# A change to a kernel

A Trainium2 kernel in raw Bass. Each change is traced through the code before it is run; then its result is given, and at the end why.

## The inputs

From the reference program:

~~~python
kernel_name = 'mk_recurrent_d2_jaxref_r8_f5b4fe'
~~~

The reference program's inputs, by name, type and shape:

~~~text
L0_attn_hidden_states: float32 [8, 256, 256]
L0_attn_Wq: float32 [3072, 256]
L0_attn_Wk: float32 [3072, 256]
L0_attn_Wv: float32 [2048, 256]
L0_attn_Wo: float32 [256, 2048]
L0_ffn_wq_gate: int32 [704, 256]
L0_ffn_s_gate: float32 [704]
L0_ffn_wq_up: int32 [704, 256]
L0_ffn_s_up: float32 [704]
L0_ffn_wq_down: int32 [256, 704]
L0_ffn_s_down: float32 [256]
L1_attn_w_qkv: float32 [768, 256]
L1_attn_q_norm_w: float32 [16]
L1_attn_k_norm_w: float32 [16]
L1_attn_w_proj: float32 [256, 256]
L1_attn_b_proj: float32 [256]
L1_ffn_router_w: float32 [8, 256]
L1_ffn_gate_w: float32 [8, 256, 176]
L1_ffn_up_w: float32 [8, 256, 176]
L1_ffn_down_w: float32 [8, 176, 256]
L1_ffn_s_gate_w: float32 [256, 352]
L1_ffn_s_gate_b: float32 [352]
L1_ffn_s_up_w: float32 [256, 352]
L1_ffn_s_up_b: float32 [352]
L1_ffn_s_down_w: float32 [352, 256]
L1_ffn_s_down_b: float32 [256]
~~~

## The kernel

This version passes the check below. Parts that the changes do not touch are left out, as marked.

~~~python
from contextlib import ExitStack
import math
import concourse.bass as bass
from concourse import mybir
F32 = mybir.dt.float32
F32R = mybir.dt.float32r
I32 = mybir.dt.int32
ALU = mybir.AluOpType
ACT = mybir.ActivationFunctionType
AX = mybir.AxisListType
P = 128
D = 256
# ... lines 13 to 16 left out
NSTEP = NTOK // STEP
# ... lines 18 to 23 left out
HT = 6
HREST = HID - (HT - 1) * P
H1, D1 = 16, 16
# ... lines 27 to 29 left out
MT = 14
# ... lines 31 to 34 left out
SCALE1 = D1 ** -0.5
# ... lines 36 to 38 left out
VHALF = VG * D1
# ... lines 40 to 45 left out
NST = NG * NSTEP
# ... lines 47 to 114 left out
def stage_first(nc, a, sh, s0, xn_dram, g_dram, wgu_dram, wd_dram, w1_dram, wp_dram):
    wg_in, wu_in, wd_in, scale_in, scale_rest_in, sd_in = (a[k] for k in ("wg", "wu", "wd", "scale", "scale_rest", "sd"))
    STEPS = (2, 3, 0, 1)
    L = HT * NSTEP
    NHID, NRAW, NSPLIT = 3, 4, 3
# ... lines 120 to 123 left out
    for i in range(len(PIECES)):
        PIECE_AT.setdefault(min(3 + i * 20 // len(PIECES), L - 2), []).append(i)
# ... lines 126 to 128 left out
    with ExitStack() as ctx:
# ... lines 130 to 147 left out
        U = [n.ps(f"up{i}") for i in range(2)]
# ... lines 149 to 170 left out
        with nc.Block() as block:
            @block.sync
            def _(sp):
# ... lines 174 to 218 left out
                for K in range(3, L):
# ... lines 220 to 242 left out
            def _(pool):
# ... lines 244 to 251 left out
                for K in range(L):
# ... lines 253 to 266 left out
            def _(act):
# ... lines 268 to 296 left out
                for K in range(L):
# ... lines 298 to 325 left out
            def _(dve):
# ... lines 327 to 390 left out
                for K in range(L):
                    si, k = divmod(K, HT)
                    dve.wait_ge(S["act_ready"], K + 1)
                    dve.scalar_tensor_tensor(out=act_g[:, K % 2, :], in0=U[K % 2][:, :], scalar=scale[:, k, 1:2],
# ... lines 395 to 419 left out
            def _(pe):
# ... lines 421 to 428 left out
                def up(K):
# ... lines 430 to 437 left out
                    for i, bank in ((0, G[K % 2]), (1, U[K % 2])):
# ... lines 439 to 463 left out
                for K in range(L):
# ... lines 465 to 470 left out
                down(L - 2)
                down(L - 1)
                keep_busy(pe, G[1], ones[:, 0:P], ones[:, :], 18)
def stage_attention0(nc, a, sh, s0, l1, xn_dram, g_dram, w1_dram, wp_dram, wgu_dram):
    UN = 2 * HG
    N = NST * UN
    NJ = 4
# ... lines 478 to 486 left out
        before = [(FIRST[u], own)] if 0 <= own < NST else []
        after = []
# ... lines 489 to 495 left out
    SLOTS = [(st, u) for st in range(-1, NST + 1) for u in range(UN if st < NST else 3)]
    ORDER = [job for slot in SLOTS for part in slot_jobs(*slot) for job in part]
# ... lines 498 to 522 left out
    with ExitStack() as ctx:
# ... lines 524 to 559 left out
        with nc.Block() as block:
# ... lines 561 to 643 left out
            def _(pool):
# ... lines 645 to 674 left out
                for st, u in SLOTS:
# ... lines 676 to 693 left out
            def _(act):
# ... lines 695 to 719 left out
                for st, u in SLOTS:
# ... lines 721 to 742 left out
            def _(dve):
# ... lines 744 to 802 left out
                for st, u in SLOTS:
# ... lines 804 to 840 left out
            def _(pe):
# ... lines 842 to 903 left out
                        if n >= 2:
                            pe.wait_ge(S["out_free"], n // 2)
                        pe.wait_ge(S["job_free"], JOB["v3", d] + 1)
                    for kc in range(2):
                        vv = [v[:, d % 2, s, 2 * bb + kc, h * DV:(h + 1) * DV] for s in range(2)]
                        pp = [pt[:, n % 2, s, kc * SEQ:(kc + 1) * SEQ] for s in range(2)]
                        i = product(pe, PO[:, bb * SEQ:(bb + 1) * SEQ], vv, pp, kc == 0, kc == 1)
                    i.then_inc(S["pv_done"], 1)
                def rest(bank, count):
                    keep_busy(pe, bank, sh.wh[:, W_O:W_O + P], sh.wh[:, W_O:W_O + 512], count)
                for st, u in SLOTS:
                    n = UN * st + u
                    first, second = slot_jobs(st, u)
                    if n == -1:
                        rest(PO, 8)
                    if 0 <= n + 1 < N:
                        scores(n + 1)
                    for job in first:
                        do_job(job)
                    if n == N - 1:
                        pe.wait_ge(S["exp_ready"], N - 1)
                        rest(PS[(N - 2) % 2], 7)
                    if 0 <= n < N:
                        turn(n)
                    if n == -2:
                        rest(PO, 8)
                    if n == N + 1:
                        rest(PS[(N - 2) % 2], 5)
                    for job in second:
                        do_job(job)
                    if 0 <= n - 1 < N:
                        values(n - 1)
                rest(PS[(N - 2) % 2], 9)
def stage_layer1(nc, sh, l1, wgu_dram, wd_dram, ct_dram, qs_dram, ks_dram, out):
    N = BATCH * H1
    L = MT * NSTEP
    NJ, NPS, NSTK, NGU, ND, NCB, NHID = 3, 1, 4, 3, 3, 3, 3
    PER_LOAD = 2
    SLOTS = range(-H1, N + 5)
    T, Q, V, S_, P_, LOG, CMB, GU, DH = 4, 12, 12, 4, 6, 20, 4, 12, 6
    COST = {"T": T, "Q0": Q, "Q1": Q, "V": V, "P0": P_, "P1": P_, "L": LOG, "C": CMB, "g": GU // 2, "G": GU // 2, "u": GU // 2, "U": GU // 2, "D0": DH, "D1": DH}
    UNIT, SLOT_GOAL, EARLY_GOAL = 10, 28.1, 18
    def X_AT(m):
        return (8, 9) if m == 0 else (8, 10)
    def attn_jobs(n):
        b, u = divmod(n, H1)
        jobs = []
        if b + 1 < BATCH and u in (0, 1, 5):
            jobs.append((("Q0", "Q1", None, None, None, "V")[u], b + 1))
        if u == 3 and b + 2 < BATCH:
            jobs.append(("T", b + 2))
        if u in (3, 4) and b >= 1:
            jobs.append((f"P{u - 3}", b - 1))
        if b + 1 < BATCH and u in X_AT(b + 1):
            jobs.append((f"X{X_AT(b + 1).index(u)}", b + 1))
        s, r = divmod(n + 12, 2 * H1)
        if r in (0, 7 if s == 0 else 5) and 0 <= s < NSTEP:
            jobs.append(("L" if r == 0 else "C", s))
        return jobs
    def cost(job):
        return COST[job[0]] if job[0] in COST else S_
    PIECES = [x for K in range(L + 2) for x in (("g", K), ("G", K), ("D0", K - 2), ("u", K), ("U", K), ("D1", K - 2))
              if x[1] >= 0 and not (K >= L and x[1] == K)]
    ITEMS, left, credit = {}, list(PIECES), 0.0
    for n in SLOTS:
        ITEMS[n] = attn_jobs(n)
        if n >= -12:
            credit += (SLOT_GOAL - UNIT if n >= 0 else EARLY_GOAL) - sum(cost(j) for j in ITEMS[n])
            if left and left[0][0] in "GU":
                credit -= cost(left[0])
                ITEMS[n] = [left.pop(0)] + ITEMS[n]
            while left and (credit >= cost(left[0]) / 2 or n == SLOTS[-1]):
                credit -= cost(left[0])
                ITEMS[n] = ITEMS[n] + [left.pop(0)]
    for s in range(NSTEP):
        items = ITEMS[2 * H1 * s - 12]
        first = items.index(("L", s))
        behind = [i for i, x in enumerate(items) if i > first and x[0][0] not in "Dgu"]
        last = behind[2] if len(behind) > 2 else len(items)
        items[first:last] = [("l", s)] + items[first + 1:last] + [("L", s)]
# ... lines 984 to 991 stand in the diff
    MERGE_AT = {max(n + 2, 2 * H1 * (s + 1) + 6) + 2 * i: (s, i) for n, s in SUM_AT.items() for i in range(4)}
    def halves(n):
        k = (len(ITEMS[n]) + 1) // 2
        return ITEMS[n][:k], ITEMS[n][k:]
    def step_of(K):
        return divmod(K, MT)
    def is_shared(K):
        return K % MT < NSH
    def routed_before(K):
        s, k = step_of(K)
        return s * ME + max(k - NSH, 0)
    def shared_before(K):
        s, k = step_of(K)
        return s * NSH + min(k, NSH)
    def experts(t):
        first, last = t * P // I1, (t * P + P - 1) // I1
        return [(e, max(e * I1 - t * P, 0), min((e + 1) * I1 - t * P, P)) for e in range(first, last + 1)]
    CB_COUNT, at = [], [0] * NCB
    for j in range(ME * NSTEP):
        at[j % NCB] += 16 * len(experts(j % ME))
        CB_COUNT.append(at[j % NCB])
    with ExitStack() as ctx:
        n_ = Names(nc, ctx, "l1_")
        x1, ident, w, wp, pt, wgu, xt = sh.x1, sh.ident, l1.w, l1.wp, l1.pt, l1.wgu, l1.xt
        s1 = n_.sb("s1", [P, 2, TT, D])
        xs = n_.sb("xs", [P, 2, 2, KC, STEP], F32R)
        qk, sqr = n_.sb("qk", [P, TB, 2 * D]), n_.sb("sqr", [P, TB, 2 * D])
        ss, rq, tq, three_halves = (n_.sb(s, [P, 4 * H1]) for s in ("ss", "rq", "tq", "three_halves"))
        tqk = n_.sb("tqk", [P, 2, 2, 2, SEQ], F32R)
        zq, sk = n_.sb("zq", [P, 2, NSTK, SEQ], F32R), n_.sb("sk", [P, NSTK, SEQ], F32R, shift=OFF)
        vc = n_.sb("vc", [P, 2, TB, H1, D1], F32R)
        vp = n_.sb("vp", [P, TB, VG, VBLK], F32R, shift=OFF)
        pr = n_.sb("pr", [P, 3, 2, SEQ])
        ot = n_.sb("ot", [P, 2, VB, SEQ], F32R, shift=OFF)
        ol, os = n_.sb("ol", [P, SEQ]), n_.sb("os", [P, VB, SEQ])
        nb, sm, ri = (n_.sb(s, [P, 3, 2]) for s in ("nb", "sm", "ri"))
        gt, ga = n_.sb("gt", [P, 2, STEP]), n_.sb("ga", [P, 2, STEP])
        gz = n_.sb("gz", [P, STEP])
        hid = n_.sb("hid", [P, NHID, 2, STEP], F32R, shift=OFF)
        wd = n_.sb("wd", [P, ND, 2, D], F32R)
        cb = n_.sb("cb", [P, NCB, STEP])
        lg, eq, oh, oh2 = (n_.sb(s, [P, TT, E]) for s in ("lg", "eq", "oh", "oh2"))
        m1 = n_.sb("m1", [P, TT])
        ct = n_.sb("ct", [E, STEP])
        y, yt = n_.sb("y", [P, 2, 2 * D]), n_.sb("yt", [P, 2, 2 * D])
        PJ = [n_.ps(f"job{i}") for i in range(NJ)]
        PS = [n_.ps(f"score{i}") for i in range(NPS)]
        PT = n_.ps("turn")
        PO = n_.ps("out")
        Y = [n_.ps(f"down{i}") for i in range(2)]
        job_free = [n_.sem(f"job_free{i}") for i in range(NJ)]
        gu_in = l1.gu_in
        zq_in, sk_in = ([n_.sem(f"{s}_in{i}") for i in range(NSTK // PER_LOAD)] for s in ("zq", "sk"))
        tqk_out = [n_.sem(f"tqk_out{i}") for i in range(2)]
        d_in, cb_in = ([n_.sem(f"{s}_in{i}") for i in range(3)] for s in ("d", "cb"))
        ct_stored = [n_.sem(f"ct_stored{i}") for i in range(2)]
        S = {s: n_.sem(s) for s in (
            "own", "consts", "zeroed", "vp_zeroed", "job_full", "xs_hi", "v_hi", "spread",
            "sq_ready", "ms_ready", "newton", "scaled", "weighted", "turned_hi",
            "score_full", "max_ready", "exp_ready", "sum_inv", "norm_ready", "turn_full", "turn_hi", "turn_free",
            "pv_done", "out_low", "out_free", "out_hi", "out_lo", "tanh_ready", "gate_done", "cmul", "hid_hi", "hid_lo", "down_done",
            "lg_exp", "cm_ready", "y_ready", "y_tanh", "y_act", "gated", "merged", "last_merged", "stored")}
        def wait_free(engine, item):
            i = JOB[item]
            engine.wait_ge(job_free[i % NJ], i // NJ + 1)
        def wait_full(engine, item):
            engine.wait_ge(S["job_full"], JOB[item] + 1)
        def stack_of(i):
            return i % (NSTK // PER_LOAD)
        def bank_of(item):
            return PJ[JOB[item] % NJ] if item in JOB else None
        def free_of(item):
            return job_free[JOB[item] % NJ]
        def tokens(m, t):
            at = (m % 2) * SEQ + t * P
            return slice(at, at + P)
        def wait_merged(engine, s):
            engine.wait_ge(S["merged"], 2 * s + 2)
        with nc.Block() as block:
            @block.sync
            def _(sp):
                def load_gu(K):
                    if K >= NGU:
                        sp.wait_ge(S["job_full"], JOB["U", K - NGU] + 1)
                    sp.dma_start(wgu[:, K % NGU].bitcast(F32), wgu_dram[K % MT]).then_inc(gu_in[K % NGU], 16)
                def load_d(K):
                    if K >= ND:
                        sp.wait_ge(S["down_done"], 2 * (K - ND) + 2)
                    sp.dma_start(wd[:, K % ND].bitcast(F32), wd_dram[K % MT]).then_inc(d_in[K % ND], 16)
                def store_combine(s):
                    wait_free(sp, ("C", s))
                    if s >= 2:
                        sp.wait_ge(S["cmul"], ME * (s - 1))
                    sp.dma_start(ct_dram[s % 2], ct[:, :]).then_inc(ct_stored[s % 2], 16)
                    sp.wait_ge(ct_stored[s % 2], 16 * (s // 2 + 1))
                def load_cb(K):
                    s, k = step_of(K)
                    j = routed_before(K)
                    if j >= NCB:
                        sp.wait_ge(S["cmul"], j - NCB + 1)
                    for e, lo, hi in experts(k - NSH):
                        sp.dma_start(cb[lo:hi, j % NCB, :], ct_dram[s % 2, e:e + 1, :].broadcast_to([hi - lo, STEP]))\
                          .then_inc(cb_in[j % NCB], 16)
                def store_stack(m, half):
                    wait_free(sp, (f"X{half}", m))
                    for low in range(2):
                        sp.dma_start(qs_dram[m % 2, half, :, :, low].rearrange("h d p n -> (h d) p n"), tqk[:, half, 0, low, :].bitcast(F32))                           .then_inc(tqk_out[half], 16)
                        sp.dma_start(ks_dram[m % 2, half, :, low].rearrange("h d p n -> h (d p) n"), tqk[:, half, 1, low, :].bitcast(F32))                           .then_inc(tqk_out[half], 16)
                def load_stack(i):
                    pair = i * PER_LOAD
                    m, p = divmod(pair, H1 // 2)
                    at = slice(pair % NSTK, pair % NSTK + PER_LOAD)
                    if p % 4 == 0:
                        sp.wait_ge(tqk_out[p // 4], 16 * 4 * (m + 1))
                    if pair >= NSTK:
                        sp.wait_ge(S["score_full"], 2 * (pair + PER_LOAD - NSTK))
                    half, j = divmod(p, 4)
                    for h in range(2):
                        own = qs_dram[m % 2, half, h, :, :, j:j + PER_LOAD].rearrange("d c p n -> (d c) (p n)")
                        sp.dma_start(zq[64 * h:64 * h + 64, h, at, :].bitcast(F32).rearrange("r p n -> r (p n)"),
                                      own.unsqueeze(0).broadcast_to([2, 2 * D1, PER_LOAD * SEQ])).then_inc(zq_in[stack_of(i)], 16)
                    own = ks_dram[m % 2, half, :, :, :, j:j + PER_LOAD].rearrange("h c d p n -> (h c d) (p n)")
                    sp.dma_start(sk[:, at, :].bitcast(F32).rearrange("r p n -> r (p n)"),
                                  own.unsqueeze(1).broadcast_to([4 * D1, 2, PER_LOAD * SEQ])).then_inc(sk_in[stack_of(i)], 16)
                def transfers(n):
                    m, u = n // H1 + 1, n % H1
                    if m < BATCH and u - 1 in X_AT(m):
                        store_stack(m, X_AT(m).index(u - 1))
                    if n % (2 * PER_LOAD) == 0 and 0 <= n // (2 * PER_LOAD) + 1 < N // (2 * PER_LOAD):
                        load_stack(n // (2 * PER_LOAD) + 1)
                def store(s):
                    for i in range(2):
                        if (s, i) == (NSTEP - 1, 1):
                            sp.wait_ge(S["last_merged"], 1)
                        else:
# ... lines 1127 to 1146 stand in the diff
            def _(pool):
                def pow_x(m):
                    pool.wait_ge(l1.ve_ready, m + 1)
                    pool.tensor_tensor(l1.rs[:, :], l1.ve[:, :], l1.mhalf[:, :], ALU.pow).then_inc(l1.rs_ready, 1)
                def root_rms(m, i):
                    if i == 0:
                        pool.wait_ge(S["ms_ready"], m + 1)
                    k = m * 12 + 4 * i
                    pool.tensor_tensor(tq[:, :], rq[:, :], rq[:, :], ALU.mult).then_inc(S["newton"], 1)
                    pool.wait_ge(S["newton"], k + 1)
                    pool.tensor_tensor(tq[:, :], tq[:, :], ss[:, :], ALU.mult).then_inc(S["newton"], 1)
                    pool.wait_ge(S["newton"], k + 2)
                    pool.tensor_tensor(tq[:, :], three_halves[:, :], tq[:, :], ALU.subtract).then_inc(S["newton"], 1)
                    pool.wait_ge(S["newton"], k + 3)
                    pool.tensor_tensor(rq[:, :], rq[:, :], tq[:, :], ALU.mult).then_inc(S["newton"], 1)
                    if i < 2:
                        pool.wait_ge(S["newton"], k + 4)
                def weigh(m):
                    pool.wait_ge(S["scaled"], m + 1)
                    pool.tensor_tensor(qk[:, :, 0:D], qk[:, :, 0:D], sh.nqk[:, :].unsqueeze(1).broadcast_to([P, TB, D]), ALU.mult)\
                        .then_inc(S["weighted"], 1)
                def spread(m, a):
                    if a == 0:
                        wait_free(pool, ("V", m))
                        pool.wait_ge(S["v_hi"], m + 1)
                    if m == 0 and a == 0:
                        pool.wait_ge(S["vp_zeroed"], 1)
                    if m >= 1:
                        pool.wait_ge(S["pv_done"], H1 * (m - 1) + 4 * a + 4)
                    for part in range(2):
                        to = vp[:, :, a, :].rearrange("p t (e w) -> p t e w", w=VSTRIDE)[:, :, :, part * VHALF:part * VHALF + D1]
                        i = pool.tensor_copy(to, vc[:, part, :, 4 * a:4 * a + 4, :])
                    i.then_inc(S["spread"], 1)
                def normalise(n):
                    pool.wait_ge(S["sum_inv"], n + 1)
                    e = pr[:, n % 3]
                    pool.tensor_tensor(e, e, ri[:, n % 3, :].unsqueeze(2).broadcast_to([P, 2, SEQ]), ALU.mult)\
                        .then_inc(S["norm_ready"], 1)
                def combine(K):
                    j = routed_before(K)
                    wait_free(pool, ("U", K))
                    pool.wait_ge(cb_in[j % NCB], CB_COUNT[j])
                    pool.tensor_tensor(ga[:, K % 2, :], ga[:, K % 2, :], cb[:, j % NCB, :], ALU.mult).then_inc(S["cmul"], 1)
                def hid_lo(K):
                    pool.wait_ge(S["hid_hi"], K + 1)
                    pool.tensor_tensor(hid[:, K % NHID, 1, :], ga[:, K % 2, :], hid[:, K % NHID, 0, :], ALU.subtract).then_inc(S["hid_lo"], 1)
                def gate_out(s, i):
                    yy = y[:, i, :].rearrange("p (t d) -> p t d", t=2)
                    pool.wait_ge(S["y_act"], 2 * s + i + 1)
                    wait_free(pool, ("P1", 2 * s + i))
                    pool.tensor_tensor(yy, yy, s1[:, s % 2, 2 * i:2 * i + 2, :], ALU.mult).then_inc(S["gated"], 1)
                def merge(s, i):
                    at = slice(s * TT + 2 * i, s * TT + 2 * i + 2)
                    yy = y[:, i, :].rearrange("p (t d) -> p t d", t=2)
                    pool.wait_ge(S["gated"], 2 * s + i + 1)
                    pool.tensor_tensor(x1[:, at, :], x1[:, at, :], yy, ALU.add).then_inc(S["merged"], 1)
                pool.memset(three_halves[:, :], 1.5).then_inc(S["consts"], 1)
                pool.wait_ge(S["consts"], 1)
                pool.wait_ge(l1.xn_ready, 2)
                pool.memset(vp[:, :, :, :].bitcast(F32), 0.0).then_inc(S["vp_zeroed"], 1)
                for n in SLOTS:
                    b, u = divmod(n, H1)
                    if b + 1 < BATCH:
                        if u in (3, 4, 5):
                            root_rms(b + 1, u - 3)
                        if u == 7:
                            weigh(b + 1)
                        if u in (6, 11, 15):
                            spread(b + 1, (u - 6 + 1) // 5)
                    if u == 2 and 0 <= b < BATCH:
                        spread(b, 3)
                    if u == 15 and 0 <= b + 1 and b + 3 < BATCH:
                        pow_x(b + 3)
                    if n in MERGE_AT and MERGE_AT[n][0] < NSTEP - 1:
                        s, i = MERGE_AT[n]
                        (merge if i % 2 else gate_out)(s, i // 2)
                    if 0 <= n + 1 < N:
                        normalise(n + 1)
                    for K in HID_AT[n]:
                        hid_lo(K)
# ... lines 1227 to 1232 left out
            def _(act):
                def job_out(item):
# ... lines 1235 to 1256 left out
                    elif name == "C":
# ... lines 1258 to 1299 left out
                def hid_hi(K):
                    if is_shared(K):
                        wait_free(act, ("U", K))
# ... lines 1303 to 1312 left out
                for n in SLOTS:
# ... lines 1314 to 1318 left out
                    if r == 1 and 0 <= s < NSTEP:
                        wait_free(act, ("L", s))
# ... lines 1321 to 1336 left out
            def _(dve):
# ... lines 1338 to 1350 left out
                def job_out(item):
# ... lines 1352 to 1381 left out
                    elif name == "L":
# ... lines 1383 to 1401 left out
                    elif name == "U":
# ... lines 1403 to 1410 left out
                def sum_squares(m):
                    dve.wait_ge(S["sq_ready"], (m + 1) * TB)
                    own(dve.tensor_reduce(ss[:, :].rearrange("p (g q) -> p g q", q=4), sqr[:, :, :].rearrange("p t (g d q) -> p (t g) q d", d=D1, q=4), AX.X, ALU.add))
                    own(dve.tensor_scalar(ss[:, :], ss[:, :], 0.5 / D1, RMS_EPS / 2, ALU.mult, ALU.add))
                    dve.tensor_scalar(rq[:, :].bitcast(I32), ss[:, :].bitcast(I32), -0.5, ROOT_BITS, ALU.mult, ALU.add)\
                       .then_inc(S["ms_ready"], 1)
                def scale_rows(m):
# ... lines 1418 to 1420 left out
                    dve.tensor_tensor(qk[:, :, :].rearrange("p t (g d q) -> p (t g) d q", d=D1, q=4),
                                      qk[:, :, :].rearrange("p t (g d q) -> p (t g) d q", d=D1, q=4),
                                      rq[:, :].rearrange("p (g q) -> p g q", q=4).unsqueeze(2).broadcast_to([P, 16, D1, 4]), ALU.mult).then_inc(S["scaled"], 1)
# ... lines 1424 to 1426 left out
                def routing(s, part):
# ... lines 1428 to 1443 left out
                    else:
# ... lines 1445 to 1447 left out
                        if s >= 1:
                            wait_full(dve, ("C", s - 1))
# ... lines 1450 to 1474 left out
                for n in SLOTS:
# ... lines 1476 to 1518 left out
                if SLOTS[-1] in SUM_AT:
                    y_act(SUM_AT[SLOTS[-1]])
# ... lines 1521 to 1527 left out
            def _(pe):
                def do_item(item):
                    name, m = item
                    if name[0] == "D":
# ... lines 1532 to 1534 left out
                        pe.wait_ge(d_in[m % ND], 16 * (m // ND + 1))
                        if k == 0 and s >= 1:
                            pe.wait_ge(S["y_ready"], 2 * (s - 1) + half + 1)
                        wh, wl = (wd[:, m % ND, q, :] for q in range(2))
# ... lines 1539 to 1590 left out
                    elif name == "C":
# ... lines 1592 to 1594 left out
                    else:
# ... lines 1596 to 1600 left out
                        if name == "g":
                            pe.wait_ge(gu_in[m % NGU], 16 * (m // NGU + 1))
                        a = g * 2 * P + c * P
                        i = product(pe, bank[:, :], [wgu[:, m % NGU, q, a:a + P] for q in range(2)],
# ... lines 1605 to 1649 left out
                for n in SLOTS:
# ... lines 1651 to 1663 left out
def program(nc, a, out):
# ... lines 1665 to 1671 left out
    qs = nc.dram_tensor("qs_scratch", [2, 2, 2, D1, 2, 4, SEQ], F32, kind="Internal").ap()
    ks = nc.dram_tensor("ks_scratch", [2, 2, 2, 2, D1, 4, SEQ], F32, kind="Internal").ap()
# ... lines 1674 to 1689 left out
def head_columns(w):
    import numpy as np
    qk = w[0:2 * D].reshape(2, 2, 4, 2, D1, D).transpose(0, 1, 3, 4, 2, 5).reshape(2 * D, D)
    return np.concatenate([qk, w[2 * D:]])
def proj_rows(w):
    import numpy as np
    rows = [[(2 * VG * j + p // D1) * D1 + p % D1 for p in range(P)] for j in range(VB)]
# ... lines 1697 to 1761 left out
~~~

## The check

Each version is built for the chip and then run in the instruction-level simulator with its race detector on. The run must end, and the outputs must be finite and agree with the reference within bounds. A version can fail by a data race, a semaphore race, a deadlock, NaN or inf, wrong values, a read of memory that it has not written, or a refusal by the build. The simulator fills memory that was never written with NaN and refuses most reads of bytes that still belong to an earlier tile.

## Change 1, to the kernel above

~~~diff
--- before.py
+++ after.py
@@ -984,8 +984,6 @@
     AT = {item: n for n in SLOTS for item in ITEMS[n]}
     ORDER = [("T", 0)] + [item for n in SLOTS for item in ITEMS[n] if item[0][0] not in "Dgul"]
     JOB = {item: i for i, item in enumerate(ORDER)}
-    OPENS = [AT["D1", K - 1 - ND] if K > ND else AT["U", K] - 2 for K in range(L + 1)]
-    STACK_AT = [[n for n in SLOTS if (OPENS[K - 1] if K else SLOTS[0] - 1) < n <= (OPENS[K] if K < L else SLOTS[-1])] for K in range(L + 1)]
     U_AT = {n: [K for K in range(L) if AT["U", K] == n] for n in SLOTS}
     HID_AT = {n: [K for K in range(L) if AT["U", K] + 1 == n] for n in SLOTS}
     SUM_AT = {AT["D1", MT * (s + 1) - 1] + 1: s for s in range(NSTEP)}
@@ -1127,20 +1125,27 @@
                             sp.wait_ge(S["merged"], 2 * s + i + 1)
                         sp.dma_start(out[s, i * 2 * P:(i + 1) * 2 * P].rearrange("(t p) d -> p t d", p=P),
                                      x1[:, s * TT + 2 * i:s * TT + 2 * i + 2, :]).then_inc(S["stored"], 16)
+                due = [SLOTS[0]]
+                def stack_until(n):
+                    while due[0] <= n:
+                        transfers(due[0])
+                        due[0] += 1
                 for K in range(L + 1):
-                    for n in STACK_AT[K]:
-                        transfers(n)
                     if 2 <= K < L:
+                        stack_until(AT["U", K - NGU] if K >= NGU else SLOTS[0])
                         load_gu(K)
                     if K >= 1:
+                        stack_until(AT["D1", K - 1 - ND] if K > ND else SLOTS[0])
                         load_d(K - 1)
                     s, k = step_of(K)
                     if k == NSH + 1 and s < NSTEP:
+                        stack_until(AT["C", s])
                         store_combine(s)
                     if K >= 1 and not is_shared(K - 1):
                         load_cb(K - 1)
                     if K >= 26 and (K - 26) % MT == 0:
                         store((K - 26) // MT)
+                stack_until(SLOTS[-1])
                 store(NSTEP - 1)
                 sp.wait_ge(S["stored"], 32 * NSTEP)
             @block.gpsimd
~~~

### Trace

1. The diff, hunk by hunk.
- Hunk 1 deletes `OPENS` and `STACK_AT`, two build-time lists that gave, per K, the slots n whose `transfers(n)` SP issues.
- Hunk 2 adds `due` and `stack_until(n)`, a build-time cursor over slots. It moves the `transfers` calls to three places inside an iteration (before `load_gu`, `load_d`, `store_combine`) plus one after the loop. Touched: the order of SP's DMAs on `tqk`, `qs_dram`, `ks_dram`, `zq`, `sk` against those on `wgu`, `wd`, `ct`, `cb`, and of SP's waits on `job_free`, `tqk_out`, `score_full` against those on `job_full`, `down_done`, `cmul`. No buffer, shape or increment changes.

2. Names and coverage. The printed uses of `STACK_AT` are the definition and the SP loop, both changed together. `due` starts at `SLOTS[0]` = -16 and only rises, so each slot is transferred at most once and in the old order. `stack_until(SLOTS[-1])` finishes the range. The keys exist: every `("U", K)` and `("D1", K)` stands in `PIECES`; `("C", s)` comes from `divmod(n + 12, 32)` with r = 7 for s = 0 (n = -5) and r = 5 after (n = 32s - 7). `K - 1 - ND` is K - 4, at least 0 when K > 3. No index fails.

3. Early slots by hand, to place U and D1. Credit starts at slot -12: 18 - 20 (L) = -2, no piece. Slot -11: 4 after V, takes g0, -2. Slot -10: 16, takes G0, u0, U0, -2. Slot -9: 16, g1, G1, u1, -2. Slot -8 (X0 costs 4): 12, U1, g2, 0. Slot -7 (X1): 14, G2, D0 of 0, 2. Slot -6: 20, u2, U2, D1 of 0, 2. Slot -5 (C): 16, g3, G3, D0 of 1, -2. Slot -4: 16, u3, U3, D1 of 1.
So U0..U3 sit at -10, -8, -6, -4, and D1 of 0 and 1 at -6 and -4.

4. What transfers do early. `store_stack(0, ·)` needs u - 1 in (8, 9), so n = -7 and -6. The first `load_stack` is n = -4 (i = 0). Old bounds were -12, -10, -8, -6 for K = 0..3, so nothing real was issued before K = 3. New: K = 1 and 2 do nothing real either; `load_gu(2)`, `load_d(0)` and `load_d(1)` keep their predecessors.
At K = 3, `stack_until(-10)` is empty and `load_gu(3)` waits for U0; `load_d(2)` follows without waiting for the two `store_stack` calls that preceded it before. Did wd slot 2 depend on them? Slots 0 and 1 of the same tensor are written with no preceding wait, and K = 2 < ND makes slot 2 a first use, so nothing in this stage reads it earlier. That closes.

5. Does X still get stored in time? NSH is left out. Whatever it is, K = 4 calls `stack_until(AT["D1", 0])` = -6, issuing n = -7 and -6. K = 5 reaches D1 of 1 = -4 and issues `load_stack(0)`, whose `tqk_out` wait of 64 is met by the four DMAs of 16 per half. Waits SP passes before that include U0, U1, U2 and down_done 2, at slots -10 to -6. If scores run one ahead, as the waits suggest (the PE loop is left out), head 0 is scored at slot -1. No cycle.

6. General deadlock test. For n = 4(i - 1), pair = 2i, the load waits `score_full >= 2 * (pair + 2 - 4)` = n, and brings heads n + 4 to n + 7. Scoring one ahead, the first use is in slot n + 3. A wait of SP satisfied at slot a therefore needs only transfers with n at most about a - 3. The new rule issues every transfer with n <= a before that wait:
- `load_gu(K)` waits for U of K - 3; `stack_until(AT["U", K - NGU])` matches it.
- `load_d(K - 1)` waits `2 * (K - 1 - ND) + 2`, which is D1 of K - 4; the argument is the same item.
- `store_combine(s)` waits C of s; the same slot.
These close even if scoring were two ahead.

7. Fewer transfers before `load_gu`: in `PIECES`, U of K - 3 stands before D1 of K - 4 (that one comes in group K - 2), so the gu wait now sees a smaller set than before. By step 6 slot AT U(K - 3) needs no more. After `load_d` the cursor is at AT D1(K - 4), exactly the old `OPENS[K]` for K > 3. So `load_cb`, whose `cmul` wait concerns a routed K at most K - 4 (its U lies earlier than that D1), and `store`, waiting on `merged`, have at least as many transfers ahead as before.

8. Transfers before `store_combine`: can one of them wait on something that needs a load behind it? For s = 1, C is at slot 25. Of those up to there, the last are n = 24, waiting score_full 24, and n = 25, which has u = 9 and stores X0 from slot 24; the bound before `load_d` may put later ones ahead too. What these two wait for is produced before C's slot 25. `store_combine` already blocks SP until C is evacuated, so every load behind it was already held until then. For s = 0, n = -7 and -6 wait on X0 and X1 at -8 and -7, before C at -5. The `cmul >= ME * (s - 1)` wait is for an earlier step. Likely closed.

9. Tail. K = L once ran all remaining transfers before `load_d(L - 1)`; now it goes to D1 of L - 4 first. `load_d(L - 1)` waits for exactly that item, and `load_cb(L - 1)` for an earlier U. `store` last fires at K = L - 2 (since -26 mod 14 = 2), not at L. The rest follows before `store(NSTEP - 1)`, so the last merge cannot be waited on with stack loads outstanding.

10. Data and semaphore races. The Trainium skill's DMA page says DMAs on one queue are not ordered against each other and that only the full completion count proves landing; so is any protection here borrowed from queue order? For these the guard is inside the unchanged function: wgu by `job_full`, wd by `down_done`, cb by `cmul`, zq and sk by `score_full`, tqk by `wait_free`, and qs/ks reads by `tqk_out`. Rewriting `qs_dram[m % 2]` at n = 16m - 7 follows, in the same transfer order, the wait score_full 16m - 8, which means heads of m - 2 were scored and their loads landed. `zq_in` and `sk_in` reuse i + 2 after the same wait. The semaphores of the reordered groups are distinct, so no wait gains a foreign increment.

11. Weighing. No illegal operand, no space growth, no lost guard. The riskiest place is the set of transfers ahead of `store_combine(s)`, such as n = 25 for s = 1. The left-out PE loop holds the remaining doubt. The forecast is that the run ends with the same values.

Verdict before the run: it passes the check (chance of passing: 92 in 100).

### Result

The version passed the check. It also gave the right result on a Trainium2 chip.

## Why change 1 passed

A near version deadlocked:

~~~text
DeadlockException: Deadlock detected!
simulate(): machine quiescent with 11 timeline(s) still parked — deadlock:
  Core 0: PE waits for SP, SP waits for PE.
  Core 0: PE is stuck at I-18159 (EventSemaphore, just before kernel.py:1620): l1_zq_in0 (Sem197) is 96 and must be >= 128. SP I-12588 (DMACopy, kernel.py:1111) would add 16, but comes 2 instructions after I-12585, where SP is stuck; 25 more instructions would add to it.
  Core 0: SP is stuck at I-12585 (DMACopy, kernel.py:1080): l1_down_done (Sem243) is 23 and must be >= 24. PE I-18172 (Matmult, kernel.py:1544) would add 1, but comes 12 instructions after I-18159, where PE is stuck; 88 more instructions would add to it.
[cut]
~~~

From that version to this one:

~~~diff
--- before.py
+++ after.py
@@ -985,6 +985,4 @@
     ORDER = [("T", 0)] + [item for n in SLOTS for item in ITEMS[n] if item[0][0] not in "Dgul"]
     JOB = {item: i for i, item in enumerate(ORDER)}
-    OPENS = [AT["U", K - NGU] if K >= NGU else SLOTS[0] for K in range(L + 1)]
-    STACK_AT = [[n for n in SLOTS if (OPENS[K - 1] if K else SLOTS[0] - 1) < n <= (OPENS[K] if K < L else SLOTS[-1])] for K in range(L + 1)]
     U_AT = {n: [K for K in range(L) if AT["U", K] == n] for n in SLOTS}
     HID_AT = {n: [K for K in range(L) if AT["U", K] + 1 == n] for n in SLOTS}
@@ -1128,13 +1126,19 @@
                         sp.dma_start(out[s, i * 2 * P:(i + 1) * 2 * P].rearrange("(t p) d -> p t d", p=P),
                                      x1[:, s * TT + 2 * i:s * TT + 2 * i + 2, :]).then_inc(S["stored"], 16)
+                due = [SLOTS[0]]
+                def stack_until(n):
+                    while due[0] <= n:
+                        transfers(due[0])
+                        due[0] += 1
                 for K in range(L + 1):
-                    for n in STACK_AT[K]:
-                        transfers(n)
                     if 2 <= K < L:
+                        stack_until(AT["U", K - NGU] if K >= NGU else SLOTS[0])
                         load_gu(K)
                     if K >= 1:
+                        stack_until(AT["D1", K - 1 - ND] if K > ND else SLOTS[0])
                         load_d(K - 1)
                     s, k = step_of(K)
                     if k == NSH + 1 and s < NSTEP:
+                        stack_until(AT["C", s])
                         store_combine(s)
                     if K >= 1 and not is_shared(K - 1):
@@ -1142,4 +1146,5 @@
                     if K >= 26 and (K - 26) % MT == 0:
                         store((K - 26) // MT)
+                stack_until(SLOTS[-1])
                 store(NSTEP - 1)
                 sp.wait_ge(S["stored"], 32 * NSTEP)
~~~

The easiest place to break is the wait inside `load_d(K)`: `sp.wait_ge(S["down_done"], 2 * (K - ND) + 2)`. SP is one in-order issuer, and PE may have to score heads, whose stacks SP must load, before it reaches that D1. The line that keeps it right is `stack_until(AT["D1", K - 1 - ND] if K > ND else SLOTS[0])` just before `load_d(K - 1)`: the bound is the slot of the very item awaited.

The near version bounded everything by `AT["U", K - NGU]`. Its message shows SP at `down_done` 24, which is `load_d(14)` at K = 15, waiting for D1 of 11. PE waited for `l1_zq_in0` 128. Each `load_stack` adds 32 there, and stack 0 serves even i, so 128 needs i = 6, the transfer of slot n = 20.

At K = 15 that version had issued only up to U of 12. `PIECES` puts D1 of 11 after U of 13, so PE could meet the missing load first. Since n = 20 came only after that `load_d`, it likely came with K = 16, whose bound is U of 13; D1 of 11 is then at slot 20 or later, and the new bound issues n = 20 in time. The rule, from code and message: a stack load that PE needs before an awaited item must precede that wait on SP.

The trace in hindsight. Step 6 decided it: each wait gets transfers up to its own item's slot, and first use of a load comes about three slots later. Step 7's order of U and D1 agrees with the near version's deadlock. 

Step 11 ranked `store_combine` as the riskiest place; the near run blocked at `load_d`, which step 6 had closed. Step 10's "tqk by `wait_free`" covers the read after the write; the guard on overwriting `tqk` stands in left-out lines.

Steps 5 and 6 rested on the left-out PE loop for scoring one ahead, and step 4's claim that K = 2 issues nothing real, like step 5's list of waits, on a left-out NSH. The result settles the open doubt that the run ends; the chip result, given separately, was right too.

To carry over. When loads and waits are reordered on one in-order issuer, check for each wait that every load the awaited engine needs before that item is issued first. Bound the loads by the slot of the awaited item itself, not of an earlier one.
